# A change to a kernel

A Trainium2 kernel in Tile for eight cores. Each change is traced through the code before it is run; then its result is given, and at the end why.

## The inputs

From the reference program:

~~~python
kernel_name = 'mk_xattn_seq_d1_seqx_r4_890192'
~~~

The reference program's inputs, by name, type and shape, before any split over the cores:

~~~text
x: bfloat16 [4, 1024, 256]
ctx_768: bfloat16 [4, 64, 192]
L0_xattn_Wq1: bfloat16 [256, 1024]
L0_xattn_Wk1: bfloat16 [256, 1024]
L0_xattn_Wv1: bfloat16 [256, 1024]
L0_xattn_Wo1: bfloat16 [1024, 256]
L0_xattn_bo1: bfloat16 [256]
L0_xattn_Wq2: bfloat16 [256, 1024]
L0_xattn_Wk2: bfloat16 [192, 1024]
L0_xattn_Wv2: bfloat16 [192, 1024]
L0_xattn_Wo2: bfloat16 [1024, 256]
L0_xattn_bo2: bfloat16 [256]
L0_xattn_Wp: bfloat16 [256, 2048]
L0_xattn_bp: bfloat16 [2048]
L0_xattn_W2: bfloat16 [1024, 256]
L0_xattn_b2: bfloat16 [256]
L0_xattn_g1: bfloat16 [256]
L0_xattn_be1: bfloat16 [256]
L0_xattn_g2: bfloat16 [256]
L0_xattn_be2: bfloat16 [256]
L0_xattn_g3: bfloat16 [256]
L0_xattn_be3: bfloat16 [256]
~~~

## The kernel

This version passes the check below. Parts that the changes do not touch are left out, as marked.

~~~python
import re
from contextlib import contextmanager
import concourse.bass as bass
import concourse.tile as tile
from concourse import mybir
from concourse.libnrt import PhysicalAddress, get_dma_mask_from_physical
from concourse.masks import make_identity
from concourse.kernels.custom_comms.operand import DstId, remote_transfer
BF = mybir.dt.bfloat16
F32 = mybir.dt.float32
ALU = mybir.AluOpType
ACTF = mybir.ActivationFunctionType
POOL = mybir.EngineType.Pool
PRE = "L0_xattn_"
D = 256
HEADS = 16
HP = HEADS // 2
CTXD = 192
NKEY2 = 64
FF = 1024
TOK = 512
EPS = 1e-5
SCALE = 0.125
PIECES = [[0], [1], [2, 3], [4, 5, 6, 7]]
# ... lines 25 to 55 stand in the diff
def input_shard_spec():
    return {
        "x": (("core_a", "core_b"), "hbm", None),
        "ctx_768": (("core_a", "core_b"), None, None),
        PRE + "Wq2": (None, "hbm"),
        PRE + "Wk2": (None, "hbm"),
        PRE + "Wv2": (None, "hbm"),
        PRE + "Wo2": ("hbm", None),
    }
class Op:
    def __init__(self, chain, engs, deps, fn, alloc=None, free=None, kind=None, tiled=False):
        self.chain, self.engs, self.deps, self.fn = chain, engs, [d for d in deps if d], fn
        self.alloc, self.free, self.kind, self.tiled = alloc, free, kind, tiled
class Chain:
    def __init__(self, name, sink):
        self.name, self.sink, self.psum, self.tiles = name, sink, {}, {}
    def add(self, engs, deps=(), fn=None, **kw):
        op = Op(self.name, {engs[0]: engs[1]} if isinstance(engs, tuple) else engs, deps, fn, **kw)
        self.sink.append(op)
        return op
def PE(us):
    return ("PE", us)
def DVE(us):
    return ("DVE", us)
def ACT(us):
    return ("ACT", us)
def GP(us):
    return ("POOL", us)
def either(dve, act):
    return {"DVE": dve, "ACT": act}
WAIT = "WAIT"
# ... lines 87 to 90 left out
class Kernel:
    def __init__(self, tc, ins, outs):
        self.tc = tc
        self.nc = tc.nc
        self.w = {k[len(PRE):]: v for k, v in ins.items() if k.startswith(PRE)}
        self.x = ins["x"]
        self.ctx = ins["ctx_768"]
        self.out = outs[0]
    def load(self, eng, name, shape, src):
        t = self.cp.tile(shape, BF, name=name)
        eng.dma_start(out=t[:], in_=src)
        return t
    def loads(self):
        nc, w, cp = self.nc, self.w, self.cp
        sp, act = nc.sync, nc.scalar
        self.xt = cp.tile([128, 4, D], BF, name="xt")
# ... lines 107 to 112 stand in the diff
        self.Wk = cp.tile([128, 2, 1024], BF, name="Wk")
        self.Wq = cp.tile([128, 2, 1024], BF, name="Wq")
        self.Wv = cp.tile([128, 2, 1024], BF, name="Wv")
        self.lnp = {}
        def col(eng, nm, n):
            t = cp.tile([128, n], BF, name="c_" + nm)
            eng.dma_start(out=t[:], in_=w[nm].rearrange("(k p) -> p k", p=128))
            if nm[0] == "g" or nm[:2] == "be":
                f = cp.tile([128, n], F32, name="f_" + nm)
                (nc.scalar.copy if nm[-1] == "1" else nc.gpsimd.tensor_copy)(f[:], t[:])
                t = f
            self.lnp[nm] = t
        def row(eng, nm):
            t = cp.tile([128, D], BF, name="r_" + nm)
            eng.dma_start(out=t[:], in_=w[nm][:].partition_broadcast(128))
            self.lnp[nm] = t
        sp.dma_start(out=self.Wk[:, :, 0:256], in_=wk[:, :, 0:256])
        act.dma_start(out=self.Wq[:, :, 0:256], in_=wq[:, :, 0:256])
        col(act, "g1", 2)
        col(act, "be1", 2)
        sp.dma_start(out=self.Wv[:, :, 0:256], in_=wv[:, :, 0:256])
# ... lines 134 to 139 stand in the diff
        t = self.cp.tile(shape, BF, name=name)
        v = t[0:1, 0, 0:1] if len(shape) == 3 else t[0:1, 0:1]
        self.nc.gpsimd.tensor_copy(v, gate)
        return t
# ... lines 144 to 159 stand in the diff
        nc, w = self.nc, self.w
        sp = nc.sync
        def big(nm, k, n):
            t = self.gated(nm, [128, k, n], gate)
            sp.dma_start(out=t[:], in_=w[nm].rearrange("(k p) n -> p k n", p=128))
            return t
        self.Wo1 = big("Wo1", 8, D)
        self.row(sp, "bo2")
        self.col(sp, "g2", 2)
        self.col(sp, "be2", 2)
        self.col(sp, "g3", 2)
        self.col(sp, "be3", 2)
        self.col(sp, "bp", 16)
        sp.dma_start(out=self.bpr[0:4], in_=w["bp"].rearrange("(g l p) -> l g p", l=4, p=128))
        self.row(sp, "b2")
        self.Wp = big("Wp", 2, 2048)
        self.W2 = big("W2", 8, D)
    def ps(self, shape, dt=F32):
        tag = self.slot
        if tag is None:
            tags = ("g0", "S0", "O0", "g1", "S1", "O1") if self.wide else ("g0", "g1")
            tag = tags[self.gn % len(tags)]
            self.gn += 1
        pool = {"S": self.pS, "O": self.po, "g": self.pg}[tag[0]]
        return pool.tile(shape, dt, name=tag, tag=tag, bufs=1)
    def evac(self, dst, src):
        (self.nc.scalar.copy if self.on == "ACT" else self.nc.vector.tensor_copy)(dst, src)
    def ln_stats(self, src, tag):
        nc, wp = self.nc, self.wp
        n = len(src)
        st = wp.tile([128, 2, 6], F32, name=f"st_{tag}", bufs=1)
        mv = wp.tile([128, 2, 2], F32, name=f"mv_{tag}", bufs=1)
        ve = wp.tile([128, 2], F32, name=f"ve_{tag}", bufs=1)
        rs = wp.tile([128, 2], F32, name=f"rs_{tag}", bufs=1)
        for i in range(n):
            nc.vector.bn_stats(st[:, i, :], src[i])
# ... lines 196 to 203 left out
    def ln_norm(self, lst):
        src, mv, rs, _, tag = lst
        xns = []
        for i, x in enumerate(src):
            xn = self.wp.tile([128, D], BF, name=f"xn_{tag}", bufs=2)
# ... lines 209 to 211 left out
    def ln_T(self, xns, gname, bname, dst, dcol):
        nc = self.nc
        n = len(xns)
        for i0 in range(0, n, 2):
            m = min(2, n - i0)
            pt = self.ps([128, 2, m, 128], BF)
            for i in range(m):
                for kt in range(2):
                    nc.tensor.transpose(pt[:, kt, i, :], xns[i0 + i][:, kt * 128:(kt + 1) * 128], self.ident[:])
            for kt in range(2):
                d, v = dst[:, kt, dcol + i0 * 128:dcol + (i0 + m) * 128], pt[:, kt].rearrange("p i t -> p (i t)")
                gc, bc = self.lnp[gname][:, kt:kt + 1], self.lnp[bname][:, kt:kt + 1]
                if kt and self.wide:
# ... lines 225 to 227 left out
    def proj_ops(self, pi):
        nc = self.nc
        hps = PIECES[pi]
        n = len(hps)
        Ko, Vo = self.K[pi][0], self.V[pi][0]
        ch = Chain(f"proj{pi}", self.ops)
        add, P = ch.add, ch.psum
        def mm(W, hp, key):
            c = slice(hp * 128, (hp + 1) * 128)
            P[key] = p = self.ps([128, TOK])
            for kt in range(2):
                nc.tensor.matmul(p[:], W[:, kt, c], self.hT[:, kt, :], start=(kt == 0), stop=(kt == 1))
        def one(W, dst, hp, key):
            m = add(PE(0.53), [], lambda: mm(W, hp, key), alloc=key)
            return add(either(0.62, 0.48), [m], lambda: self.evac(dst, P[key][:]), free=key)
        def q():
            for hp in hps:
                self.have["Q", hp] = one(self.Wq, self.QT[:, hp, :], hp, f"q{hp}")
        if pi == 0:
            q()
        done = []
        for k, hp in enumerate(hps):
            e = one(self.Wk, Ko[:, k, :], hp, f"k{hp}")
            self.have["K", hp, 0] = e
            done.append(e)
        per = 4 // n
        c = slice(hps[0] * 128, (hps[-1] + 1) * 128)
        def mv(it):
            P["v"] = p = self.ps([128, 512])
            for j in range(per):
                for kt in range(2):
                    nc.tensor.matmul(p[:, j * n * 128:(j + 1) * n * 128],
                                     self.hT[:, kt, (it + j) * 128:(it + j + 1) * 128], self.Wv[:, kt, c],
                                     start=(kt == 0), stop=(kt == 1))
            P["v", it] = p
        def ev(it):
            self.evac(
# ... lines 265 to 267 left out
        for it in range(0, 4, per):
            m = add(PE(0.53), [], lambda it=it: mv(it), alloc=f"v{it}")
            vs.append(add(either(0.62, 0.48), [m], lambda it=it: ev(it), free=f"v{it}"))
        vdone = vs[-1] if len(vs) == 1 else add((WAIT, 0.0), vs)
        snd = add(GP(0.5), done + vs, lambda: self.send_piece(pi))
        arr = self.have["arr", pi] = add((WAIT, 2.6 if pi < 3 else 4.0), [snd])
        for hp in hps:
            self.have["K", hp, 1] = arr
            self.have["V", hp, 0] = vdone
            self.have["V", hp, 1] = arr
        if pi:
            q()
    def send_piece(self, pi):
        self.send_pair(self.cc.sems[pi], (self.K[pi], self.V[pi]), 2)
    def send_pair(self, sem, parts, split):
        tc, cc = self.tc, self.cc
        for arm in tc.SwitchCoreId([POOL], n=128):
            me = arm.pa.phys
            pa = PhysicalAddress.from_phys(me ^ 1)
            mask = get_dma_mask_from_physical(me, me ^ 1)
            engs = [e for e in range(16) if mask >> e & 1]
            assert len(engs) == 16
            tr = []
            for i, (s, d) in enumerate(parts):
                s, d = flat(s), flat(d)
                eng = engs[i::split]
                tr.append(remote_transfer(
                    dst_ids=[DstId(rid=pa.rid, pnc=pa.pnc)],
                    dma_engine_mask=sum(1 << e for e in eng),
                    remote_sem=sem.sem, src=s, dst=d))
            cc.remote_dma_fused(tr)
        cc.wait_inc(sem, 16, acquire=[d[:] for _, d in parts])
    def qk(self, st):
        hp, c0, nit, t = st["hp"], st["c0"], st["nit"], st["t"]
        nc = self.nc
        pi = next(i for i, p in enumerate(PIECES) if hp in p)
        k = PIECES[pi].index(hp)
# ... lines 305 to 307 left out
        q0 = c0 * 128
        S = st["S"] = self.pS.tile([128, 2, 512], F32, name=st["tag"], tag=st["tag"], bufs=1)
        for l in range(per):
            half, jj = divmod(t * per + l, 4)
            Kp = self.K[pi][half]
            for h in range(2):
                nc.tensor.matmul(
                    S[:, h, l * W:(l + 1) * W],
                    Kp[h * 64:(h + 1) * 64, k, jj * 128:(jj + 1) * 128],
                    self.QT[h * 64:(h + 1) * 64, hp, q0:q0 + W], start=True, stop=True)
    def exp(self, st):
        P = st["P"] = self.wp.tile([128, 2, 512], BF, name="P", bufs=4)
        self.nc.scalar.activation(P[:], st["S"][:], ACTF.Exp, scale=SCALE)
    def av(self, st):
        t, k, nit = st["t"], st["k"], st["nit"]
        nc = self.nc
        P = st["P"]
# ... lines 325 to 328 left out
        O = self.O
        for l in range(per):
            half, jj = divmod(t * per + l, 4)
            Vp = self.V[st["pi"]][half]
# ... lines 333 to 343 left out
    def attention_ops(self):
        nc, wp = self.nc, self.wp
        ch = Chain("att", self.ops)
        add, have = ch.add, self.have
        steps = []
        for ci, (c0, nit) in enumerate(CHUNKS):
            for hp in range(8):
                for t in range(2 * nit):
                    n = len(steps)
                    steps.append(dict(hp=hp, ci=ci, c0=c0, nit=nit, t=t, u=n % 4, un=n // 4, tag=f"S{n % 2}",
# ... lines 354 to 357 left out
        for n, st in enumerate(steps):
            hp, ci, un = st["hp"], st["ci"], st["un"]
            half = st["t"] // st["nit"]
            qs.append(add(PE(0.27), [have["Q", hp], have["K", hp, half], back(qs, 1), back(es, 2)],
                          lambda st=st: self.qk(st), alloc=("S", n), tiled=True))
            es.append(add(ACT(0.9), [qs[-1], back(es, 1), back(avs, 4)], lambda st=st: self.exp(st),
                          free=("S", n), kind="exp"))
            avs.append(add(PE(0.27), [es[-1], have["V", hp, half], back(avs, 1)], lambda st=st: self.av(st),
                           alloc=("O", un) if st["u"] == 0 else None, tiled=True))
# ... lines 367 to 378 left out
            def norm(U=U):
                U["on"] = wp.tile([128, 4, 64], BF, name="on", bufs=4)
                (nc.vector if self.on == "DVE" else nc.gpsimd).tensor_tensor(
                    U["on"][:], U["Os"][:, :, 0:64], U["rl"].unsqueeze(2).to_broadcast([128, 4, 64]), op=ALU.mult)
            def turn(U=U):
                U["pt"] = self.ps([128, 2, 128], BF)
                for i in range(2):
                    nc.tensor.transpose(U["pt"][:, i, :],
                                        U["on"][:, 2 * i:2 * i + 2, :].rearrange("p h e -> p (h e)"), self.ident[:])
            def put(U=U, st=st, hp=hp, ci=ci):
                if ci not in oT:
                    oT[ci] = wp.tile([128, 8, 256], BF, name="oT", bufs=3)
                pt = U["pt"]
                if st["nit"] == 2:
                    self.evac(oT[ci][:, hp, :], pt[:].rearrange("p i t -> p (i t)"))
                else:
                    self.evac(oT[ci][:, hp - 1:hp + 1, 0:128], pt[:])
            u0s.append(add(DVE(0.34), [avs[-1], back(u3s, 3)], lambda j=join: j(0), free=("O0", un)))
            u1 = add(DVE(0.34), [u0s[-1]], lambda j=join: j(1), free=("O1", un))
            u2 = add(DVE(0.1), [u1], recip)
            u3s.append(add({"DVE": 0.34, "POOL": 0.6}, [u2, back(ts, 4)], norm))
            ts.append(add(PE(0.14), [u3s[-1]], turn, alloc=("T", un)))
            e = add(either(0.2, 0.3), [ts[-1]], put, free=("T", un))
            for h in ([hp] if st["nit"] == 2 else [hp - 1, hp]):
# ... lines 403 to 426 stand in the diff
                c = slice(hp * 128, (hp + 1) * 128)
                nc.tensor.matmul(p[:, hp, :], self.Wk2[:, 0, c], ctxT[:, 0, :], start=True, stop=False)
                nc.tensor.matmul(p[:, hp, :], self.Wk2[:, 1, c], ctxT[:, 1, :], start=False, stop=True)
# ... lines 430 to 436 stand in the diff
            nc.tensor.matmul(p[:], ctxTT[:, 1, :], self.Wv2[:, 1, :], start=False, stop=True)
        def ev():
            pv = P["v"][:].rearrange("p (k h e) -> p k h e", h=2, e=64)
# ... lines 440 to 469 stand in the diff
        have["Wo1"], have["Wp"], have["W2"] = (add((WAIT, us), [gate]) for us in (3.5, 6.5, 8.0))
    def c_ops(self, ti, oT, oi, direct, safe=False):
        nc, wp = self.nc, self.wp
        oc = slice(oi * 128, (oi + 1) * 128)
        ch = Chain(f"c{ti}", self.ops)
        add, P = ch.add, ch.psum
        have = {} if safe else self.have
        Wo1, Wp, W2, cross = (have.get(k) for k in ("Wo1", "Wp", "W2", "cross"))
        def tile(nm, shape, dt=BF, tag=None):
            tag = f"{tag or nm}_{ti}"
            if tag not in ch.tiles or ch.tiles[tag][0] != nm:
                ch.tiles[tag] = nm, wp.tile(shape, dt, name=tag, tag=tag, bufs=1)
            return ch.tiles[tag][1]
        def norm(x, extra, dep):
            src = {}
            def stats():
                src["l"] = self.ln_stats([x()], ti)
            def scale():
                src["x"] = self.ln_norm(src["l"])
            s0 = add(DVE(0.8), [dep], stats)
            s1 = add(GP(0.5), [s0], lambda: self.ln_pow(src["l"]))
            s2 = add(DVE(0.33), [s1], scale)
            more = add(GP(0.62), [s2], lambda: nc.gpsimd.tensor_tensor(x(), x(), self.lnp[extra][:], op=ALU.add))
            return src, s2, more
        def turn(src, gname, bname, hT, dep, lb):
            def mm():
                P["t"] = self.ps([128, 2, 128], BF)
                for kt in range(2):
                    nc.tensor.transpose(P["t"][:, kt, :], src["x"][0][:, kt * 128:(kt + 1) * 128], self.ident[:])
            def ev(kt):
                gc, bc = self.lnp[gname][:, kt:kt + 1], self.lnp[bname][:, kt:kt + 1]
                if self.on == "ACT":
                    nc.scalar.activation(hT()[:, kt, :], P["t"][:, kt, :], ACTF.Identity, bias=bc, scale=gc)
                else:
                    nc.vector.tensor_scalar(hT()[:, kt, :], P["t"][:, kt, :], gc, bc, ALU.mult, ALU.add)
            t = add(PE(0.14), [dep], mm, alloc=lb)
            return [add(either(0.26, 0.35), [t], lambda: ev(0), free=lb),
                    add(either(0.26, 0.35), [t], lambda: ev(1), free=lb)]
        def x2():
            return tile("x2", [128, D], F32)[:]
        def x3():
            return tile("x3", [128, D], F32)[:]
        def wo1(lo, hi):
            if lo == 0:
                P["a"] = self.ps([128, D])
            for hp in range(lo, hi):
                nc.tensor.matmul(P["a"][:], oT()[:, hp, oc], self.Wo1[:, hp, :], start=(hp == 0), stop=(hp == 7))
        heads = [have.get(("oT", ti, hp)) for hp in range(8)]
        if ti == 3:
            a1 = add(PE(0.8), heads[:6] + [Wo1], lambda: wo1(0, 6), alloc="a1")
            a1 = add(PE(0.27), [a1] + heads[6:], lambda: wo1(6, 8))
        else:
            a1 = add(PE(1.07), heads + [Wo1], lambda: wo1(0, 8), alloc="a1")
        a2 = add(DVE(0.35), [a1, have.get(("xb", ti))],
                 lambda: nc.vector.tensor_tensor(x2(), P["a"][:], self.xb[:, ti, :], op=ALU.add), free="a1")
# ... lines 525 to 528 left out
        def P2():
            return tile("P2", [128, 8, 128], tag="PG")
        def s2(t):
            P[t] = p = self.ps([128, 4, 128])
            for l in range(4):
                for kt in range(2):
                    nc.tensor.matmul(p[:, l, :], self.A[t][:, kt, l * 128:(l + 1) * 128], h2T()[:, kt, :],
                                     start=(kt == 0), stop=(kt == 1))
        def ex(t):
            nc.scalar.activation(P2()[:, t * 4:(t + 1) * 4, :], P[t][:], ACTF.Exp, scale=SCALE)
        if safe:
            e = [add(PE(1), hs, lambda: self.cross_safe(h2T(), P2()))] * 2
        else:
            e = []
            for t in range(2):
                m = add(PE(0.53), hs + [cross], lambda t=t: s2(t), alloc=t)
                e.append(add(ACT(0.48), [m], lambda t=t: ex(t), free=t, kind="exp"))
        def o2():
            return tile("o2", [128, 8, 2, 64])
        def av2(h0, n):
            P[h0 + 8] = p = self.ps([128, 2 * n, 65])
            for j in range(n):
                nc.tensor.matmul(p[:, 2 * j:2 * j + 2, :], P2()[:, h0 + j, :], self.V2[(h0 + j) // 4][:, (h0 + j) % 4],
                                 start=True, stop=True)
        def nrm(h0, n):
            p = P[h0 + 8]
            o = 64 + ti * 16 + 2 * h0
# ... lines 556 to 560 left out
        for h0, n in ((0, 3), (3, 3), (6, 2)):
            m = add(PE(0.2), e[:1] if h0 == 0 else e, lambda h0=h0, n=n: av2(h0, n), alloc=h0 + 8)
            os.append(add(DVE(0.6), [m], lambda h0=h0, n=n: nrm(h0, n), free=h0 + 8))
# ... lines 564 to 566 left out
        def to2():
            P["o"] = pt = self.ps([128, 8, 128], BF)
            for hp in range(8):
                nc.tensor.transpose(pt[:, hp, :], o2()[:, hp].rearrange("p h e -> p (h e)"), self.ident[:])
        def eo2(g):
            s = slice(g * 4, (g + 1) * 4)
            self.evac(o2T()[:, s], P["o"][:, s])
        m = add(PE(0.53), os, to2, alloc="o")
        eo = [add(either(0.34, 0.48), [m], lambda: eo2(0), free="o"),
              add(either(0.34, 0.48), [m], lambda: eo2(1), free="o")]
        def wo2():
            P["a"] = self.ps([128, D])
            for hp in range(8):
                nc.tensor.matmul(P["a"][:], o2T()[:, hp, :], self.Wo2[hp // 4][:, hp % 4, :], start=(hp == 0), stop=(hp == 7))
        m = add(PE(1.07), eo, wo2, alloc="a2")
        dep = add(DVE(0.35), [m, more], lambda: nc.vector.tensor_tensor(x3(), P["a"][:], x2(), op=ALU.add), free="a2")
# ... lines 583 to 590 left out
        def ff(f, biased=False):
            P[f + 20] = p = self.ps([128, 4, 128])
# ... lines 593 to 595 left out
            for l in range(4):
                for kt in range(2):
                    nc.tensor.matmul(p[:, l, :], self.Wp[:, kt, (f + l) * 128:(f + l + 1) * 128], h3T()[:, kt, :],
                                     start=(kt == 0 and not biased), stop=(kt == 1 and (l == 3 or not biased)))
        def gate(t):
# ... lines 601 to 607 left out
        def w2(t):
            if t == 0:
                P["a"] = self.ps([128, D])
            for kt in range(t * 4, t * 4 + 4):
                nc.tensor.matmul(P["a"][:], u()[:, kt, :], self.W2[:, kt, :], start=(kt == 0), stop=(kt == 7))
        def yo():
            P["y"] = tile("y", [128, D])
            nc.vector.tensor_tensor(P["y"][:], P["a"][:], x3(), op=ALU.add)
        us = []
        if direct:
            gs = []
            for t in range(2):
                m = add(PE(0.8), hs + [Wp], lambda t=t: ff(8 + t * 4, True), alloc=28 + 4 * t)
                gs.append(add(ACT(0.48), [m], lambda t=t: gate(t), free=28 + 4 * t, kind="gelu"))
            for t in range(2):
                m = add(PE(0.8), hs + [Wp], lambda t=t: ff(t * 4, True), alloc=20 + 4 * t)
                us.append(add(DVE(0.62), [m, gs[t]], lambda t=t: glu(t), free=20 + 4 * t))
        else:
            ms = []
            for dst, f0 in ((gl, 8), (u, 0)):
                for t in range(2):
                    f = f0 + t * 4
                    m = add(PE(0.53), hs + [Wp], lambda f=f: ff(f), alloc=f + 20)
                    ms.append(add(DVE(0.62), [m], lambda dst=dst, t=t, f=f: bias(dst, t, f), free=f + 20))
            g = add(ACT(0.95), ms, lambda: nc.scalar.activation(gl()[:], gl()[:], ACTF.Gelu), kind="gelu")
            us = [add(DVE(0.62), [g], lambda: nc.vector.tensor_tensor(u()[:], gl()[:], u()[:], op=ALU.mult))] * 2
        m0 = add(PE(0.53), [us[0], W2], lambda: w2(0), alloc="a3")
        m1 = add(PE(0.53), [m0, us[1]], lambda: w2(1))
        y = add(DVE(0.35), [m1, more], yo, free="a3", kind="y")
        add(GP(0.3), [y], lambda: (self.gather_safe if safe else self.gather)(ti, P["y"]))
# ... lines 638 to 648 stand in the diff
        T = {}
        def compare():
            T["t"] = t = wp.tile([128, 128], F32, name="ok0", bufs=1)
            T["ok"] = ok = wp.tile([128, 128], F32, name="ok1", bufs=1)
            nc.gpsimd.tensor_scalar(t[:], self.rl[:], SAFE_LO, None, ALU.is_ge)
            nc.gpsimd.tensor_scalar(ok[:], self.rl[:], SAFE_HI, None, ALU.is_le)
            nc.gpsimd.tensor_tensor(ok[:], ok[:], t[:], op=ALU.mult)
        def lowest():
            T["low"] = wp.tile([128, 1], F32, name="okm", bufs=1)
            nc.vector.tensor_reduce(T["low"][:], T["ok"][:], axis=mybir.AxisListType.X, op=ALU.min)
        def send():
            fl = wp.tile([128, 2], BF, name="okf", bufs=1)
            nc.gpsimd.tensor_scalar(fl[:], T["low"][:].to_broadcast([128, 2]), -1.0, 1.0, ALU.mult, ALU.add)
            sem = cc.sems[len(PIECES) + 4]
            inc = cc.remote_dma_broadcast_einops(self.flags[:], fl[:], remote_sem=sem, repeat="R p f -> S p R f")
            cc.wait_inc(sem, inc, acquire=[self.flags[:]])
        c = add(GP(0.9), self.cross_done, compare)
        add(GP(0.4), [add(DVE(0.2), [c], lowest)], send)
    def unsafe(self):
        nc, cp = self.nc, self.cp
        m = cp.tile([1, 1], F32, name="flm")
        i = cp.tile([1, 1], mybir.dt.int32, name="fli")
# ... lines 671 to 674 left out
    def cross_safe(self, h2T, P2):
        nc, wp = self.nc, self.wp
        S = self.pS.tile([128, 2, 512], F32, name="S", tag="S", bufs=2)
        for g in range(2):
            for kt in range(2):
                nc.tensor.matmul(S[:, g, :], h2T[:, kt, :], self.A[g][:, kt, :],
                                 start=(kt == 0), stop=(kt == 1))
        Sv = S[:].rearrange("p g (h k) -> p (g h) k", k=64)
# ... lines 683 to 688 left out
        pt = self.ps([128, 8, 128], BF)
        for hp in range(8):
            nc.tensor.transpose(pt[:, hp, :], Pt[:, hp * 128:(hp + 1) * 128], self.ident[:])
        nc.vector.tensor_copy(P2[:], pt[:])
    def gather_safe(self, ti, y):
        nc, cc = self.nc, self.cc
        g, sem = self.gsafe[ti], cc.sems[len(PIECES) + 5 + ti]
        inc = cc.remote_dma_broadcast_einops(g[:], y[:], remote_sem=sem, repeat="R p f -> S p R f")
        cc.wait_inc(sem, inc, acquire=[g[:]])
        ov = self.out.rearrange("b n d -> (b n) d").rearrange("(r t p) d -> p r t d", r=8, p=128)
        nc.sync.dma_start(out=ov[:, :, ti, :], in_=g[:])
    def redo(self):
        nc, wp = self.nc, self.wp
        self.wide = False
        for ti in range(4):
            oT = wp.tile([128, 8, 128], BF, name="oTs", bufs=1)
            for hp in range(8):
                pi = next(i for i, p in enumerate(PIECES) if hp in p)
                k = PIECES[pi].index(hp)
                on = wp.tile([128, 2, 64], BF, name="ons", bufs=2)
                for h in range(2):
                    r = slice(h * 64, (h + 1) * 64)
                    S = self.pS.tile([128, 2, 512], F32, name="S", tag="S", bufs=2)
                    for half in range(2):
                        nc.tensor.matmul(S[:, half, :], self.QT[r, hp, ti * 128:(ti + 1) * 128],
                                         self.K[pi][half][r, k, :], start=True, stop=True)
                    Sv = S[:].rearrange("p a b -> p (a b)")
# ... lines 716 to 720 left out
                    pt = self.ps([128, 8, 128], BF)
                    for j in range(8):
                        nc.tensor.transpose(pt[:, j, :], Pt[:, j * 128:(j + 1) * 128], self.ident[:])
                    PT = wp.tile([128, 8, 128], BF, name="PTs", bufs=2)
                    nc.vector.tensor_copy(PT[:], pt[:])
                    O = self.po.tile([128, 65], F32, name="O0", tag="O0", bufs=1)
                    for j in range(8):
                        nc.tensor.matmul(O[:], PT[:, j, :],
                                         self.V[pi][j // 4][:, j % 4, (k * 2 + h) * 65:(k * 2 + h + 1) * 65],
# ... lines 730 to 733 left out
                pt = self.ps([128, 128], BF)
                nc.tensor.transpose(pt[:], on[:].rearrange("p h e -> p (h e)"), self.ident[:])
                nc.vector.tensor_copy(oT[:, hp, :], pt[:])
            self.ops = []
            self.c_ops(ti, lambda: oT, 0, True, safe=True)
            for op in self.ops:
                self.on = next(iter(op.engs))
                op.fn()
    def order(self):
        left = {i for i, op in enumerate(self.ops) if WAIT not in op.engs}
        for i, eng, bank in re.findall(r"(\d+)([PVAG])(\d?)", ORDER):
            op = self.ops[int(i)]
            left.remove(int(i))
            self.on = {"P": "PE", "V": "DVE", "A": "ACT", "G": "POOL"}[eng]
            self.slot = ("O0", "O1", "S0", "S1", "g0", "g1")[int(bank)] if bank else None
# ... lines 749 to 751 left out
        self.slot = self.on = None
    def run(self):
        tc, nc = self.tc, self.nc
        with tc.sbuf_pool(name="const", bufs=1) as cp, tc.tile_pool(name="dr", bufs=1, space=bass.MemoryType.DRAM) as dp:
            self.cp = cp
            self.flags = cp.tile([128, 8, 2], BF, name="flags")
            self.gsafe = [dp.tile([128, 8, D], BF, name=f"gsafe{ti}") for ti in range(4)]
            self.ident = cp.tile([128, 128], BF, name="ident")
            self.mhalf = cp.tile([128, 4], F32, name="mhalf")
            self.ind = cp.tile([128, 4, 128], BF, name="ind")
            self.bpr = cp.tile([128, 4, 128], BF, name="bpr")
            self.rl = cp.tile([128, 128], F32, name="rl")
            self.hT = cp.tile([128, 2, TOK], BF, name="hT")
            self.QT = cp.tile([128, 8, TOK], BF, name="QT")
            self.xb = cp.tile([128, 4, D], F32, name="xb")
            self.A = [cp.tile([128, 2, 512], BF, name=f"A{o}") for o in "op"]
            self.K2b = cp.tile([128, 4, 128], BF, name="K2b")
            self.V2 = [cp.tile([128, 4, 2, 65], BF, name=f"Vx{o}") for o in "op"]
            self.Wo2 = [cp.tile([128, 4, D], BF, name=f"Wo2{o}") for o in "op"]
            self.ctxT = cp.tile([128, 2, 64], BF, name="ctxT")
            self.ctxTT = cp.tile([128, 2, 128], BF, name="ctxTT")
            self.K, self.V, self.gath = [], [], []
            for pi, hps in enumerate(PIECES):
                n = len(hps)
                self.K.append([cp.tile([128, n, TOK], BF, name=f"K{pi}{o}") for o in "op"])
                self.V.append([cp.tile([128, 4, n * 130], BF, name=f"V{pi}{o}") for o in "op"])
            for ti in range(4):
                self.gath.append(cp.tile([128, 8, D], BF, name=f"gath{ti}"))
            self.loads()
            warm = cp.tile([128, 512], BF, name="warm")
            nc.vector.memset(warm[:], 0.0)
            nc.vector.memset(self.mhalf[:], -0.5)
            make_identity(nc, self.ident[:])
            for pi, hps in enumerate(PIECES):
                nc.gpsimd.memset(
                    self.V[pi][0][:].rearrange("p j (h e) -> p j h e", e=65)[:, :, :, 64:65], 1.0)
            nc.gpsimd.memset(self.K2b[:], 0.0)
            nc.gpsimd.memset(self.V2[0][:], 0.0)
            for h in range(2):
                nc.gpsimd.memset(self.V2[0][h * 64:(h + 1) * 64, :, h, 64:65], 1.0)
            nc.gpsimd.memset(self.bpr[:], 0.0)
            nc.gpsimd.tensor_copy(self.ind[:], self.ident[:, 0:4].unsqueeze(2).to_broadcast([128, 4, 128]))
# ... lines 794 to 800 stand in the diff
                                                     mybir.EngineType.DVE}):
                        self.emit(warm)
                with tc.If(self.unsafe(), preferred_fallthrough_block=False):
                    with self.pools("r"):
                        self.redo()
    @contextmanager
    def pools(self, tag):
        tc = self.tc
        with (
            tc.sbuf_pool(name="work" + tag, bufs=2) as self.wp,
            tc.psum_pool(name="pS" + tag, bufs=2) as self.pS,
            tc.psum_pool(name="pO" + tag, bufs=1) as self.po,
            tc.psum_pool(name="pG" + tag, bufs=2) as self.pg,
        ):
            yield
    def emit(self, warm):
        nc, wp = self.nc, self.wp
        self.wide = True
        self.slot = self.on = None
        self.gn = 0
        self.cross_done, self.have = [], {}
        pw = self.po.tile([128, 512], F32, name="O0", tag="O0", bufs=1)
        for _ in range(WARM):
            nc.tensor.matmul(pw[:], warm[:, 0:128], warm[:], start=True, stop=True)
        lst = []
# ... lines 826 to 831 stand in the diff
        for _ in range(2):
            nc.tensor.matmul(pw[:], warm[:, 0:128], warm[:], start=True, stop=True)
        self.ops = []
        self.proj_ops(0)
        k = 0
        for op in self.ops:
            if op.fn:
                if len(op.engs) > 1:
                    self.on = "ACT" if k % 2 == 0 else "DVE"
                    k += 1
                op.fn()
        self.wide = False
        self.ops = []
        self.have["arr", 0] = arr = Chain("proj0", self.ops).add((WAIT, 3.2))
        self.have["K", 0, 1] = self.have["V", 0, 1] = arr
        add = Chain("xb", self.ops).add
        for i in range(4):
            self.have["xb", i] = add(GP(0.62), [], lambda i=i: nc.gpsimd.tensor_tensor(
                self.xb[:, i, :], self.xt[:, i, :], self.lnp["bo1"][:], op=ALU.add))
        for pi in range(1, len(PIECES)):
            self.proj_ops(pi)
        oT = self.attention_ops()
        self.cross_ops()
        for ci, (c0, nit) in enumerate(CHUNKS):
            for i in range(nit):
                self.c_ops(c0 + i, lambda ci=ci: oT[ci], i, ci > 0)
        self.flag_ops()
        self.order()
def kernel(tc, ins, outs):
    Kernel(tc, ins, outs).run()
~~~

## The check

Each version is built for the chip and then run in the instruction-level simulator with its race detector on. The run must end, and the outputs must be finite and agree with the reference within bounds. A version can fail by a data race, a semaphore race, a deadlock, NaN or inf, wrong values, a read of memory that it has not written, or a refusal by the build. The simulator fills memory that was never written with NaN and refuses most reads of bytes that still belong to an earlier tile. Tile gives a tile its slot at its first write; tiles of one tag take their slots in the order in which the code first writes them, while other ready work may be reordered; a deadlock over slots is found when the kernel is built.

## Change 1, to the kernel above

~~~diff
--- before.py
+++ after.py
@@ -25,31 +25,31 @@
 CHUNKS = [(0, 2), (2, 1), (3, 1)]
 WARM = 12
 ORDER = """
-1G 7P4 38P5 4G 8A 55P 3G 39A 58P 2G 11P4 56A 15P5 12A 57P 5P4 16A 19P5 59A 6V 61P 20A 60P 64P 9G 62A 26P4
-24P5 65A 27V 73P 63P 25A 66P 76P 67V 74A 17P4 68V 18A 69V 13P5 70V 75P 79P 14A 34P4 22G 36P5 77A 80A 35V 78P
-82P 37V 30P4 42P5 83A 31V 91P 43A 94P 81P 84P 32P4 92A 85V 343G 40P5 86V 33A 87V 97P 88V 93P 95A 49P4 41V
-28P5 98A 50V 100P 109P 29A 96P 99P 45G 47P4 101A 345P5 112P 110A 48V 102P 115P 346V 352P4 103V 113A 348P5
-104V 347G 353V 118P 116A 111P 105V 127P 349V 114P 117P 119A 106G 71P4 107P5 72V 130P 108V 128A 120P 133P
-360G 121V 51P4 131A 122V 356P5 123V 136P 134A 52V 129P 124G 132P 137A 145P 357V 135P 125P4 89P5 126V 138P
-90V 146A 148P 139V 151P 354P4 140V 141V 149A 350P5 355V 147P 142G 154P 152A 150P 351V 163P 153P 358G 155A
-143P4 144V 53P5 164A 166P 156P 54V 169P 157V 167A 158V 159V 172P 165P 160V 170A 168P 181P 171P 173A 161P4
-162V 184P 174P 182A 175V 187P 176V 185A 177V 190P 178V 183P 188A 186P 179P5 180V 199P 191A 189P 192P 202P
-200A 193V 205P 194V 195V 203A 201P 196V 208P 204P 206A 197P4 198V 217P 364P5 209A 218A 409P4 365V 366V 220P
-223P 410V 207P 367G 210P 221A 411V 226P 368V 412G 211V 224A 370P5 212V 235P 227A 369G 372V 371V 219P 213V
-222P 413V 238P 225P 214V 228P 236A 414G 373P4 229V 375P5 239A 230V 231V 374A 241P 232V 244P 376A 237P 240P
-379P4 242A 377P5 243P 380V 253P 245A 381P4 378V 246P 256P 254A 382V 215P5 383P4 247V 216V 233P5 248V 257A
-385V 259P 384A 234V 255P 249V 262P 250V 386P5 260A 251P4 263A 387V 271P 252A 274P 258P 261P 388V 264P 272A
-415P5 389G 265V 277P 275A 416V 266V 278A 280P 390V 267V 273P 417V 276P 392P4 268V 391G 418P5 394V 281A 393V
-279P 289P 419A 292P 282P 420P4 283V 290A 397P5 284V 285V 293A 291P 398V 295P 421A 286G 298P 426P4 424P5 296A
-294P 427V 297P 307P 425V 299A 401P4 269P5 308A 402V 310P 270A 300P 313P 301V 422P5 395P4 311A 302V 423V 316P
-396V 309P 314A 312P 315P 303V 325P 317A 304V 428P5 305P4 326A 430V 318P 429V 306A 328P 331P 319V 431P4 320V
-329A 321V 322V 454P5 432V 332A 323P4 433V 334P 324V 327P 455V 330P 434G 333P 456V 399P2 335A 287P4 435V 400V
-336P 457G 288A 437P5 337V 436G 438A 439V 497P3 338V 458V 444P4 339V 446P2 445V 442P0 459G 447V 440P5 340G
-403A 341P1 460P4 443V 342A 441V 461A 498P 462A 404V 463P2 499V 448A 405P0 500V 406P 449V 465P1 501G 407V
-464A 502V 450P5 408G 467P4 466A 504P3 451P 503G 468V 506A 469P0 505A 471P2 452V 453G 507P1 472V 509P4 508A
-470V 511P3 510A 473P5 513P2 512V 515P1 475V 474A 516V 514V 476P0 477V 517P4 541G 478V 518A 542V 519A 479G
-543G 480V 520P3 482P5 481G 521V 484A 483V 522V 485P1 523G 489P2 524V 487P0 526P4 525G 486A 527V 528A 491P3
-488A 490V 533P5 492V 535P1 529P4 531P0 530A 493P2 534V 532A 494P 536V 537P3 495V 538P 496G 539V 540G
+11P4 3G 17P5 4G 12A 55P 1G 18A 58P 15P4 2G 56A 24P5 345G 16A 57P 61P 25A 7P4 5P5 59A 62A 8V 60P 64P 6V 26P4
+9G 13P5 65A 27V 63P 14A 66P 73P 67V 76P 19P4 68V 69V 74A 42P5 20A 70V 75P 79P 77A 43V 22G 40P4 28P5 80A 41V
+82P 29A 91P 78P 81P 36P4 83A 34P5 92A 37V 94P 35A 97P 343G 84P 30P4 85V 95A 38P5 86V 31A 87V 100P 88V 93P
+98A 96P 39V 32P4 47P5 101A 33V 109P 112P 48A 99P 45G 102P 49P4 110A 103V 71P5 104V 115P 105V 113A 106V 111P
+116A 114P 50V 118P 72V 117P 127P 119A 51P4 89P5 128A 52V 130P 90A 133P 120P 53P5 354G 131A 121V 107P4 122V
+136P 123V 134A 54V 129P 137A 145P 124G 108V 132P 135P 148P 138P 146A 125P5 139V 151P 126V 140V 149A 350P4
+141V 147P 142V 152A 154P 150P 351V 163P 153P 155A 143P5 348P4 144V 166P 164A 156P 349V 169P 157V 167A 158V
+346P5 159V 172P 160V 165P 170A 168P 171P 347V 181P 173A 161P4 352G 162V 174P 184P 182A 175V 187P 176V 177V
+185A 183P 178V 186P 190P 188A 179P5 180V 199P 189P 191A 202P 192P 200A 193V 205P 194V 203A 195V 201P 196V
+208P 204P 206A 197P4 198V 217P 207P 209A 358P5 218A 210P 359V 220P 360V 223P 221A 211V 403P4 361G 212V 362V
+226P 224A 404V 219P 235P 213V 222P 363G 405V 227A 225P 238P 214G 228P 236A 215P5 406G 364P4 229V 230V 239A
+241P 216V 231V 237P 242A 232V 244P 240P 407V 233P5 365V 245A 234V 253P 366V 243P 408G 409P5 369P4 410V 254A
+411V 256P 259P 370A 246P 247V 257A 412P5 248V 414P4 249V 260A 262P 250V 255P 413A 271P 416P5 415A 258P 261P
+417V 263A 420P4 418P5 264P 421V 272A 274P 419V 277P 251P4 265V 266V 275A 422P5 278A 424V 280P 252V 273P 423V
+276P 267V 289P 279P 268V 281A 425P4 290A 269P5 426V 282P 270A 292P 283V 295P 284V 448P4 285V 293A 286V 287P5
+296A 427V 291P 288A 298P 449V 307P 428G 294P 297P 450V 299A 429V 367P5 300P 451G 308A 310P 452V 313P 430G
+368A 301V 454P4 375P5 453G 302V 311A 303V 456V 309P 314A 304V 316P 312P 455V 315P 376V 325P 317A 457P4 459P5
+326A 328P 458A 318P 460A 331P 319V 465P4 461P5 320V 329A 321V 327P 466V 334P 322G 332A 330P 323P4 462V 463P2
+305P5 324V 335A 333P 464V 306A 336P 491P4 337V 338V 467P3 339V 373P5 340V 431P2 341P0 468V 469A 371P1 374V
+342A 432A 372V 470P3 433A 492P 471V 377P0 493V 494V 440P5 379A 438P2 378A 436P1 472V 495G 380P3 496V 473G
+439V 498P4 497G 474V 500A 434P0 499V 476P2 381V 475G 382V 478A 503P4 477A 501P3 504A 441V 502A 383G 481P2
+505P4 437V 509P5 483P3 506V 384V 507P1 485P4 482A 510V 385G 386P2 508V 486V 387A 479P5 388A 535G 511P1 435V
+480A 512V 393P4 513A 484V 389P2 536V 514P0 442A 537G 390V 443V 487P5 515V 488P 516V 391P1 489V 444P3 517G
+445P 392V 490G 518V 395P2 520P0 446V 522V 519G 521A 447G 396V 529P5 394V 525P1 397A 523P3 526A 398V 524A
+527P0 530V 399P2 528V 400P 401V 531P4 402G 532P 533V 534G
 """
 SAFE_LO, SAFE_HI = 1e-15, 1e15
 GROUP = [list(range(8))]
@@ -107,6 +107,18 @@
         xs = self.x.rearrange("o (t p) d -> p (o t) d", p=128)
         sp.dma_start(out=self.xt[:, 0:2], in_=xs[:, 0:2])
         act.dma_start(out=self.xt[:, 2:4], in_=xs[:, 2:4])
+        self.ctxt = cp.tile([64, CTXD], BF, name="ctxt")
+        act.dma_start(out=self.ctxt[:], in_=self.ctx.rearrange("o k d -> (o k) d"))
+        self.Wk2 = cp.tile([128, 2, 512], BF, name="Wk2")
+        self.Wv2 = cp.tile([128, 2, 512], BF, name="Wv2")
+        for t in (self.Wk2, self.Wv2):
+            nc.gpsimd.memset(t[64:128, 1, :], 0.0)
+        def tall(t, nm):
+            sp.dma_start(out=t[:, 0, :], in_=w[nm][0:128, :])
+            sp.dma_start(out=t[0:64, 1, :], in_=w[nm][128:192, :])
+        tall(self.Wk2, "Wk2")
+        self.Wq2 = cp.tile([128, 2, 512], BF, name="Wq2")
+        act.dma_start(out=self.Wq2[:], in_=w["Wq2"].rearrange("(k p) n -> p k n", p=128))
         wk = w["Wk1"].rearrange("(k p) n -> p k n", p=128)
         wq = w["Wq1"].rearrange("(k p) n -> p k n", p=128)
         wv = w["Wv1"].rearrange("(k p) n -> p k n", p=128)
@@ -134,6 +146,7 @@
         sp.dma_start(out=self.Wk[:, :, 256:1024], in_=wk[:, :, 256:1024])
         sp.dma_start(out=self.Wv[:, :, 256:1024], in_=wv[:, :, 256:1024])
         sp.dma_start(out=self.Wq[:, :, 256:1024], in_=wq[:, :, 256:1024])
+        tall(self.Wv2, "Wv2")
         row(sp, "bo1")
         self.col, self.row = col, row
     def gated(self, name, shape, gate):
@@ -144,16 +157,6 @@
     def loads_1(self, gate):
         nc, w = self.nc, self.w
         sp = nc.sync
-        self.ctxt = self.gated("ctxt", [64, CTXD], gate)
-        sp.dma_start(out=self.ctxt[:], in_=self.ctx.rearrange("o k d -> (o k) d"))
-        self.Wk2 = self.gated("Wk2", [128, 2, 512], gate)
-        self.Wv2 = self.gated("Wv2", [128, 2, 512], gate)
-        for t, s in ((self.Wk2, w["Wk2"]), (self.Wv2, w["Wv2"])):
-            nc.gpsimd.memset(t[64:128, 1, :], 0.0)
-            sp.dma_start(out=t[:, 0, :], in_=s[0:128, :])
-            sp.dma_start(out=t[0:64, 1, :], in_=s[128:192, :])
-        self.Wq2 = self.gated("Wq2", [128, 2, 512], gate)
-        sp.dma_start(out=self.Wq2[:], in_=w["Wq2"].rearrange("(k p) n -> p k n", p=128))
         nc.gpsimd.tensor_copy(self.Wo2[0][0:1, 0, 0:1], gate)
         sp.dma_start(out=self.Wo2[0][:], in_=w["Wo2"].rearrange("(k p) n -> p k n", p=128))
     def loads_2(self, gate):
@@ -403,24 +406,16 @@
                 for i in range(st["nit"]):
                     self.have["oT", st["c0"] + i, h] = e
         return oT
-    def cross_ops(self):
+    def cross_start(self):
         nc, cp = self.nc, self.cp
-        ctxT, ctxTT = self.ctxT, self.ctxTT
-        ch = Chain("cross", self.ops)
-        add, P, have = ch.add, ch.psum, self.have
-        gate = add(GP(1.5), [have["arr", 2]], lambda: self.loads_1(self.V[2][1][0:1, 0, 0:1]))
-        here = add((WAIT, 3.5), [gate])
+        ctxT, P = self.ctxT, {}
         def t0():
             P["c"] = p = self.ps([128, 2, 64], BF)
             nc.tensor.transpose(p[:, 0, :], self.ctxt[:, 0:128], self.ident[0:64, 0:64])
             nc.tensor.transpose(p[0:64, 1, :], self.ctxt[:, 128:192], self.ident[0:64, 0:64])
         def e0():
-            nc.vector.tensor_copy(ctxT[:, 0, :], P["c"][:, 0, :])
-            nc.vector.tensor_copy(ctxT[0:64, 1, :], P["c"][0:64, 1, :])
-        def twice():
-            for h in range(2):
-                nc.gpsimd.tensor_copy(ctxTT[:, 0, h * 64:(h + 1) * 64], ctxT[:, 0, :])
-                nc.gpsimd.tensor_copy(ctxTT[0:64, 1, h * 64:(h + 1) * 64], ctxT[0:64, 1, :])
+            nc.scalar.copy(ctxT[:, 0, :], P["c"][:, 0, :])
+            nc.scalar.copy(ctxT[0:64, 1, :], P["c"][0:64, 1, :])
         def k2():
             P["k"] = p = self.ps([128, 4, 64])
             for hp in range(4):
@@ -430,7 +425,31 @@
         def ek():
             for h in range(2):
                 r = slice(h * 64, (h + 1) * 64)
-                nc.vector.tensor_copy(self.K2b[r, :, h * 64:(h + 1) * 64], P["k"][r, :, :])
+                nc.scalar.copy(self.K2b[r, :, h * 64:(h + 1) * 64], P["k"][r, :, :])
+        self.Wq2T = cp.tile([128, 4, D], BF, name="Wq2T")
+        def wt():
+            P["w"] = p = self.ps([128, 4, D], BF)
+            for hp in range(4):
+                for kt in range(2):
+                    nc.tensor.transpose(p[:, hp, kt * 128:(kt + 1) * 128],
+                                        self.Wq2[:, kt, hp * 128:(hp + 1) * 128], self.ident[:])
+        t0()
+        e0()
+        k2()
+        ek()
+        wt()
+        nc.scalar.copy(self.Wq2T[:], P["w"][:])
+    def cross_ops(self):
+        nc, cp = self.nc, self.cp
+        ctxT, ctxTT = self.ctxT, self.ctxTT
+        ch = Chain("cross", self.ops)
+        add, P, have = ch.add, ch.psum, self.have
+        gate = add(GP(1.5), [have["arr", 2]], lambda: self.loads_1(self.V[2][1][0:1, 0, 0:1]))
+        here = add((WAIT, 3.5), [gate])
+        def twice():
+            for h in range(2):
+                nc.gpsimd.tensor_copy(ctxTT[:, 0, h * 64:(h + 1) * 64], ctxT[:, 0, :])
+                nc.gpsimd.tensor_copy(ctxTT[0:64, 1, h * 64:(h + 1) * 64], ctxT[0:64, 1, :])
         def v2():
             P["v"] = p = self.ps([128, 512])
             nc.tensor.matmul(p[:], ctxTT[:, 0, :], self.Wv2[:, 0, :], start=True, stop=False)
@@ -440,30 +459,19 @@
             for h in range(2):
                 r = slice(h * 64, (h + 1) * 64)
                 nc.vector.tensor_copy(self.V2[0][r, :, h, 0:64], pv[r, :, h, :])
-        Wq2T = cp.tile([128, 4, D], BF, name="Wq2T")
-        def wt():
-            P["w"] = p = self.ps([128, 4, D], BF)
-            for hp in range(4):
-                for kt in range(2):
-                    nc.tensor.transpose(p[:, hp, kt * 128:(kt + 1) * 128],
-                                        self.Wq2[:, kt, hp * 128:(hp + 1) * 128], self.ident[:])
         def a(kt):
             P["a", kt] = p = self.ps([128, 4, 128])
             for hp in range(4):
-                nc.tensor.matmul(p[:, hp, :], Wq2T[:, hp, kt * 128:(kt + 1) * 128], self.K2b[:, hp, :],
+                nc.tensor.matmul(p[:, hp, :], self.Wq2T[:, hp, kt * 128:(kt + 1) * 128], self.K2b[:, hp, :],
                                  start=True, stop=True)
-        c0 = add(DVE(0.35), [add(PE(0.14), [here], t0, alloc="c")], e0, free="c")
-        tw = add(GP(0.7), [c0], twice)
-        k0 = add(DVE(0.6), [add(PE(0.3), [c0], k2, alloc="k")], ek, free="k")
+        tw = add(GP(0.7), [], twice)
         v0 = add(DVE(0.7), [add(PE(0.53), [tw], v2, alloc="v")], ev, free="v")
-        w0 = add(either(0.66, 0.95), [add(PE(0.53), [here], wt, alloc="w")],
-                 lambda: self.evac(Wq2T[:], P["w"][:]), free="w")
         done = [v0]
         for kt in range(2):
-            m = add(PE(0.27), [w0, k0], lambda kt=kt: a(kt), alloc=f"a{kt}")
+            m = add(PE(0.27), [], lambda kt=kt: a(kt), alloc=f"a{kt}")
             done.append(add(either(0.62, 0.48), [m], lambda kt=kt: self.evac(
                 self.A[0][:, kt, :], P["a", kt][:].rearrange("p j k -> p (j k)")), free=f"a{kt}"))
-        snd = add(GP(0.5), done, lambda: self.send_pair(
+        snd = add(GP(0.5), done + [here], lambda: self.send_pair(
             self.cc.sems[len(PIECES) + 9], (self.A, self.V2, self.Wo2), 3))
         have["cross"] = add((WAIT, 3.6), [snd])
         gate = add(GP(1.3), [have["arr", 3]], lambda: self.loads_2(self.V[3][1][0:1, 0, 0:1]))
@@ -638,11 +646,12 @@
     def gather(self, ti, y):
         nc, cc = self.nc, self.cc
         g = self.gath[ti]
-        sem = cc.sems[len(PIECES) + ti]
-        inc = cc.remote_dma_broadcast_einops(g[:], y[:], remote_sem=sem, repeat="R p f -> S p R f")
-        cc.wait_inc(sem, inc, acquire=[g[:]])
         ov = self.out.rearrange("b n d -> (b n) d").rearrange("(r t p) d -> p r t d", r=8, p=128)
-        nc.sync.dma_start(out=ov[:, :, ti, :], in_=g[:])
+        parts = [(0, 128, len(PIECES) + ti)] if ti < 3 else [(0, 64, len(PIECES) + 3), (64, 128, len(PIECES) + 10)]
+        for lo, hi, k in parts:
+            inc = cc.remote_dma_broadcast_einops(g[lo:hi], y[lo:hi], remote_sem=cc.sems[k], repeat="R p f -> S p R f")
+            cc.wait_inc(cc.sems[k], inc, acquire=[g[lo:hi]])
+            nc.sync.dma_start(out=ov[lo:hi, :, ti, :], in_=g[lo:hi])
     def flag_ops(self):
         nc, wp, cc = self.nc, self.wp, self.cc
         add = Chain("flag", self.ops).add
@@ -794,7 +803,7 @@
             nc.gpsimd.memset(self.ctxT[64:128, 1, :], 0.0)
             nc.gpsimd.memset(self.ctxTT[64:128, 1, :], 0.0)
             outs = [t[1][:] for t in self.K + self.V + [self.A, self.V2, self.Wo2]] + [t[:] for t in self.gath + self.gsafe + [self.flags]]
-            with tc.collective(replica_groups=GROUP, sems=len(PIECES) + 10, shared_outs=outs) as cc:
+            with tc.collective(replica_groups=GROUP, sems=len(PIECES) + 11, shared_outs=outs) as cc:
                 self.cc = cc
                 with self.pools("m"):
                     with tc.manual_schedule(engines={mybir.EngineType.PE, mybir.EngineType.Activation, POOL,
@@ -826,6 +835,7 @@
         for a in range(2):
             lst.append(self.ln_stats([self.xt[:, 2 * a + i, :] for i in range(2)], f"in{a}"))
             self.ln_pow(lst[-1])
+        self.cross_start()
         xns = [self.ln_norm(v) for v in lst]
         for a in range(2):
             self.ln_T(xns[a], "g1", "be1", self.hT, 256 * a)
~~~

### Trace

1. The diff, hunk by hunk.
 - `ORDER`: a new list of op numbers, engines and banks.
 - `loads`: `ctxt`, `Wk2`, `Wv2` and `Wq2` become plain const tiles loaded early on `nc.sync`/`nc.scalar`; rows 64..127 of `t[:, 1, :]` are zeroed by GpSimd. `tall(self.Wv2, ...)` comes later.
 - `loads_1`: only the gated `Wo2[0]` load is left.
 - `cross_ops` is split: `cross_start` emits `t0`, `e0`, `k2`, `ek`, `wt` and a copy at once, with copies on ScalarE and three `self.ps` tiles. The chain loses those ops; `here` moves to the send.
 - `gather`: for ti 3, two halves of 64 partitions, with semaphore index 14 added.
 - `sems=len(PIECES) + 11`, that is 15.
 - `emit`: `self.cross_start()` between the statistics and `ln_norm`.

2. Does `ORDER` number the ops as the code now adds them? Op 0 is the WAIT and 1..4 are `xb`. proj1 takes 5..12, proj2 13..27, proj3 28..54. Attention has 64 steps of three ops and 16 units of six, 288 in all: 55..342. Cross then runs: 343 gate, 344 WAIT, 345 `twice`, 346/347 `v2`/`ev`, 348/349 and 350/351 for `a`, 352 send, 353 WAIT, 354 gate, 355..357 WAITs. The string has `343G`, `345G`, `346P5`, `347V`, `348P4`, `349V`, `350P4`, `351V`, `352G`, `354G`, and `c0` starts at `358P5`. The flag ops end the list as `535G`, `536V`, `537G`. The numbering fits.

3. Who writes the moved operands before their first read? `loads()` writes `ctxt` by DMA. `Wk2[:, 0, :]`, `Wk2[0:64, 1, :]` and the memset of `[64:128, 1, :]` cover all of `Wk2`; the same holds for `Wv2`. `Wq2` is loaded whole. `ctxT[64:128, 1, :]` is zeroed before `emit`, and `e0` writes `ctxT[:, 0, :]` and `ctxT[0:64, 1, :]`. `K2b` is memset before `ek` fills its diagonal blocks. Every byte has a writer, and Tile derives the waits from the tile accesses.

4. Are the new copies legal? `nc.scalar.copy` reads PSUM and writes bf16 into SBUF. The Trainium skill's PSUM page lets ScalarE read PSUM in any dtype; the narrow-write rule concerns PSUM destinations only. `t0` writes bf16 transposes of a bf16 input. `wt` writes `[128, 4, 256]` bf16: 4 × 256 × 2 = 2048 bytes, exactly one bank. Legal.

5. Do the split gathers share a semaphore? ti 0..2 use 4..6; ti 3 uses 7 and 14. The flags use 8, the safe gathers 9..12, the cross send 13. Index 14 is the last of 15 and has no other user. The halves touch rows 0..63 and 64..127, and each output DMA reads only the half just acquired. No shared count.

6. Which PSUM slots does `cross_start` take? In `emit`, `self.wide = True`, `self.slot = self.on = None` and `self.gn = 0` come first. `ps` then picks from `("g0", "S0", "O0", "g1", "S1", "O1")` by `gn`. The statistics loop before it has bn_stats on VectorE and `ln_pow`; some of those lines are left out, but nothing printed there takes a PSUM tile.
 - `t0`: gn 0, tag `g0`.
 - `k2`: gn 1, tag `S0`.
 - `wt`: gn 2, tag `O0`, from `self.po`, `bufs=1`.

7. Who holds `O0` at that moment? `pw = self.po.tile([128, 512], F32, name="O0", tag="O0", bufs=1)` is created earlier in `emit`, and its first write is the first of the 12 `WARM` matmuls. `pw` therefore owns the single `O0` slot before `cross_start` begins. Is `pw` finished by then? After the two `ln_T` calls stands `for _ in range(2): nc.tensor.matmul(pw[:], warm[:, 0:128], warm[:], start=True, stop=True)`. These are two more accesses to `pw`, later in the code than `wt`.

8. The same walk for the code before the change: the two `ln_T` calls each take one tile, gn 0 → `g0` and gn 1 → `S0`. The two late `pw` matmuls follow, and only then does the first projection take gn 2 → `O0`. All uses of `pw` came before the next `O0` tile. With `cross_start` three places of the cycle are consumed first, so `wt` reaches `O0` while `pw` still has uses ahead. `ln_T` moves to `g1` and `S1`.

9. Follow the wait. A tile's release depends on all its accessors, so `pw`'s release needs the two late matmuls. The first transpose of `wt` writes the new `O0` tile and needs that release. Both are TensorE instructions, and `wt` is written first. Could the scheduler pull the two matmuls forward, as they read only `warm`? The block stands under `tc.manual_schedule(engines={mybir.EngineType.PE, ...})`, which names PE, so TensorE keeps the written order: `wt`, the `ln_T` transposes, then the `pw` matmuls. `wt` waits for a release that only instructions behind it on the same queue can bring. That is a cycle.

10. Could a second slot break it? The tile call passes `bufs=1` for both, and the tag is the same `O0`. The pool offers one slot. The cycle stands, and it is independent of timing.

11. The remaining places, briefly. `twice` reads `ctxT` on GpSimd in SBUF, not PSUM. `a` reads `self.Wq2T`, written whole by the copy in `cross_start`. `Wo2[0]` is still loaded by `loads_1`, op 343, before the send, op 352. No second fault found.

12. Weighing: operands, semaphores and numbering close. The `O0` slot does not: `wt` asks for the only slot of a tag whose holder `pw` is written again later on the same in-order engine. This is certain on every schedule that keeps TensorE's written order, and it is met at build time, before any value is computed. The one doubt is whether the manual schedule could let the late `pw` matmuls move up. The forecast is a deadlock over the `O0` slot.

Verdict before the run: it deadlocks (chance of passing: 7 in 100).

### Result

The version deadlocked.

~~~text
concourse.bass_interp.DeadlockException: Deadlock detected!
Tile O0_261 (needed by I-262, InstMatmult from kernel.py::434) is waiting for a slot of tag 'O0' (without tag= or offset=, a tile's tag is its name) of pool 'pOm' (bufs=1); all of that tag's slots are held by O0_211.
If the tiles on a line above must be live at the same time, raise bufs= for their tag or give some of them another tag.
Core 0, ins I-263, InstMatmult from kernel.py::434 deadlocked waiting for instruction I-262, InstMatmult from kernel.py::434 to start in instruction I-263
Core 0, ins I-264, InstMatmult from kernel.py::434 deadlocked waiting for instruction I-262, InstMatmult from kernel.py::434 to start in instruction I-264
Core 0, ins I-266, InstMatmult from kernel.py::434 deadlocked waiting for instruction I-264, InstMatmult from kernels/tile_own_a
~~~

## Trying a fix

Step 9 found this fault. `O0_261` is the tile of `wt`, whose first transpose is I-262, printed as InstMatmult; `O0_211` is `pw`, still owed its two late matmuls. Pool `pOm` gives the tag one slot. Line 434's other waits queue behind I-262; the message is cut.

~~~diff
--- before.py
+++ after.py
@@ -438,4 +438,5 @@
         k2()
         ek()
+        self.gn += 1
         wt()
         nc.scalar.copy(self.Wq2T[:], P["w"][:])
~~~

Skipping `O0` puts `wt` on `g1`, whose bank holds its 2048 bytes. The two `ln_T` tiles then take `S1` and `O1`, and projection 0 takes `g0`, `S0`, `O0`, the last only after the late `pw` matmuls. Fixing only the tag of `wt` would have handed `O0` to `ln_T`. No tile or byte is added. The remaining risk is a fault hidden in the new `ORDER` or in the half gathers, neither of which was reached before. Chance of passing: 85 in 100.

The patched version passed the check.

The pass confirms that a rotation which gives `O0` to no other tile before the late `pw` matmuls lets the build end, and that the new `ORDER` and the half gathers pass together, though no hunk was tested alone; the patched version was not run on a chip. Tile schedules when it leaves its context, so the failed build had already traced `order` and the half gathers; what neither had reached was a finished schedule and the simulator. The patch cures the fault for the check and takes back no line of the change. It rests on position: another wide tile added before those matmuls would need a recount.

## Why change 1 failed

The deciding rule is Tile's, seen in the message: a tile waits until its tag has a free slot, and a slot is free only after the last use of its holder. TensorE keeps the written order here, so that last use may not stand behind the waiting write.

In the kernel before the change only the two `ln_T` tiles, gn 0 and 1, came before the last use of `pw`; the projection reached `O0` afterwards.

On a chip. The build stops while the instructions are being ordered, so no program exists and nothing reaches a chip.

The trace in hindsight. The forecast reached the real cause. Steps 6 to 9 decided it.

Step 6 leaned on left-out statistics lines, guessed to take no PSUM tile; the message's tag `O0` fits that. Step 2's later numbers depend on left-out lines of `c_ops`; the message of the failed build says nothing of them, and the pass of the patched version, which runs the same `ORDER`, agrees with them. The doubt in step 12, whether the late `pw` matmuls could move up, is settled: the build deadlocked.

To carry over. When a change adds tiles taken from a rotating list of tags, recount the rotation for the new tiles and for those they shift. Check that none lands on a tag whose slots are all held by tiles with a use that is kept behind its first write, as by the written order of one engine here.
